# A change to a kernel

A Trainium2 kernel in raw Bass. Each change is traced through the code before it is run; then its result is given, and at the end why.

## The inputs

From the reference program:

~~~python
kernel_name = 'mk_prb_d2_jaxref_r8_fa9b73'
~~~

The reference program's inputs, by name, type and shape:

~~~text
L0_attn_x: float32 [4, 1024, 128]
L0_attn_Wqkv: float32 [128, 384]
L0_attn_bqkv: float32 [384]
L0_attn_Wout: float32 [128, 128]
L0_attn_bout: float32 [128]
L0_ffn_wqkv: float32 [24, 128]
L0_ffn_w1: float32 [8, 704, 128]
L0_ffn_w2: float32 [8, 128, 352]
L1_attn_W_in: float32 [128, 512]
L1_attn_conv_k: float32 [4, 128, 256]
L1_attn_conv_b: float32 [256]
L1_attn_W_x: float32 [256, 96]
L1_attn_W_dt: float32 [64, 256]
L1_attn_b_dt: float32 [256]
L1_attn_A_log: float32 [256, 16]
L1_attn_D: float32 [256]
L1_attn_W_out: float32 [256, 128]
L1_ffn_w_gate: float32 [352, 128]
L1_ffn_w_up: float32 [352, 128]
L1_ffn_w_down: float32 [128, 352]
~~~

## The kernel

This version passes the check below. Parts that the changes do not touch are left out, as marked.

~~~python
from contextlib import ExitStack
import numpy as np
import concourse.bass as bass
from concourse import mybir
F32 = mybir.dt.float32
BF16 = mybir.dt.bfloat16
I32 = mybir.dt.int32
U32 = mybir.dt.uint32
ALU = mybir.AluOpType
ACT = mybir.ActivationFunctionType
AX = mybir.AxisListType
P = 128
B, N = 4, 1024
TILES = N // P
HALF = N // 2
HEADS, DH = 16, 8
BAND = 64
NPAD = N + 2 * BAND
SETS = 4
HPS = HEADS // SETS
EXPERTS, F = 8, 352
CH = [(0, 128), (128, 128), (256, 96)]
DI, NST, DTR, TAPS = 256, 16, 64, 4
# ... lines 24 to 29 left out
def program(nc, x, Wqkv, bqkv, Wout, bout, wr, w1, w2, W_in, conv_k, conv_b, W_x, W_dt, b_dt, A_log, Dp, W_out,
# ... lines 31 to 33 left out
    b_d = nc.dram_tensor("b_d", [NST, N], F32, kind="Internal").ap()
    with ExitStack() as ctx:
        def sb(name, shape, dt=F32, where=ctx):
            return where.enter_context(nc.sbuf_tensor(name, shape, dt))
# ... lines 38 to 42 left out
        wout_s = sb("wout_s", [P, SETS, P])
# ... lines 44 to 48 left out
        wo2_s = sb("wo2_s", [P, 2, P])
        wguT = sb("wguT", [P, 2 * F])
        wdT = sb("wdT", [P, 3, P])
        sel = sb("sel", [96, 2 * NST], BF16)
        ident = sb("ident", [P, P])
# ... lines 54 to 64 left out
        D_s = sb("D_s", [P, 2])
        A_s = sb("A_s", [P, 2, NST])
# ... lines 67 to 70 left out
        x1 = sb("x1", [P, TILES, P])
        xq = sb("xq", [P, TILES, P])
# ... lines 73 to 77 left out
        sres = sb("sres", [P, 2, N])
        u = sb("u", [P, 2, N])
        delta = sb("delta", [P, 2, N])
        du = sb("du", [P, 2, N])
        bcp = sb("bcp", [96, N], BF16)
        carry = sb("carry", [P, 2, NST])
        x_in = sb("x_in", [P, TILES, P])
        xn0 = sb("xn0", [P, TILES, P])
# ... lines 86 to 97 left out
        with ExitStack() as sec:
            pt = [sb(f"pt{i}", [P, HPS, 2, P], F32, sec) for i in range(2)]
# ... lines 100 to 103 left out
            turned = sb("turned", [P, HALF], F32, sec)
            rden = sb("rden", [P, HALF // 32], F32, sec)
            att = sb("att", [P, SETS, N], F32, sec)
            xqT = [sb(f"xqT{i}", [P, P], F32, sec) for i in range(2)]
            tg = [sb(f"tg{i}", [P, F], F32, sec) for i in range(2)]
            hb = sb("hb", [P, TILES, F], F32, sec)
            tq = sb("tq", [P, 2 * F], F32, sec)
# ... lines 111 to 117 stand in the diff
            bc = sb("bc", [96, N], F32, sec)
            bch = [sb(f"bch{i}", [96, N], BF16, sec) for i in range(2)]
# ... lines 120 to 149 left out
        ps = ctx.enter_context(nc.psum_tensor("ps", [P, 8, 512], F32))
        def bank(i, n=1):
            return ps[:, i:i + n, :].rearrange("p a b -> p (a b)")
        S = {name: sem(name) for name in SIGNALS}
        S["st_in"] = [sem(f"st_in{i}") for i in range(STAGES)]
        S["b_in"] = [sem(f"b_in{i}") for i in range(RING)]
        block = ctx.enter_context(nc.Block())
        def nth(name, k):
            return k + 1 + CREDIT.get(name, 0)
        def settle(eng):
            eng.sem_inc(S["settled"], 1)
# ... lines 161 to 191 left out
        def rounder(b0, k):
# ... lines 193 to 198 stand in the diff
            chain(dve.tensor_reduce(am, src.rearrange("p (n k) -> p n k", k=BLK), AX.X, ALU.max, apply_absolute_value=True))
            chain(dve.tensor_scalar(am, am, 1.0 / 6.0, least, ALU.mult, ALU.max))
# ... lines 201 to 214 left out
        def _(sp):
# ... lines 216 to 263 left out
            def store_b(b1):
                sp.wait_ge(S["bc_r"], b1 * 3 + 1)
                settle(sp)
# ... lines 267 to 297 stand in the diff
                        sp.wait_ge(S["nmT_r"], nth("nmT_r", v))
# ... lines 299 to 305 left out
                        if s == 1:
                            for s2 in range(2, 4):
                                sp.wait_ge(S["pv_p"], nth("pv_p", (b0 * SETS + s2 - 2) * TILES + TILES - 1))
                                settle(sp)
                                for a in range(2):
# ... lines 311 to 323 stand in the diff
            n = 0
# ... lines 325 to 368 left out
            pool.memset(rows[:, BAND + N:NPAD], NEG).then_inc(S["rowset"], 1)
            for name, k in CREDIT.items():
# ... lines 371 to 415 stand in the diff
                quarters = [hb[:, 2 * k:2 * k + 2, :].rearrange("p i d -> p (i d)") for k in range(4)]
# ... lines 417 to 420 left out
                def over(k):
                    v = quarters[k]
                    pool.wait_ge(S["q_scale"], (b1 * 4 + k) * 3 + 3)
                    pool.tensor_tensor(blocks(v), blocks(v), each(rinv[:, k, :]), ALU.mult).then_inc(S["q_over"], 1)
                def back(k):
                    v, f = quarters[k], b1 * 4 + k
                    pool.wait_ge(S["q_round"], f * 3 + 3)
# ... lines 428 to 444 stand in the diff
            ctx.enter_context(nc.allow_non_contiguous_dma(reason="biases and per-channel constants, a few KB"))
# ... lines 446 to 580 left out
            def M(b0, b1):
                def silu(k):
# ... lines 583 to 588 left out
# ... lines 589 to 595 stand in the diff
                    act.wait_ge(S["h_s"], nth("h_s", 2 * (t - 1) + g))
                    act.activation(decay_bank(g), delta[:, g, tb * HALF:(tb + 1) * HALF], ACT.Exp,
                                   scale=A_s[:, g, n_:n_ + 1]).then_inc(S["dA_r"], 1)
                def keep(t, g):
                    if b1 is None or t >= NST:
                        return
                    act.wait_ge(S["h_s"], nth("h_s", 2 * (b1 * 2 * NST + t) + g))
                    act.copy(carry[:, g, t:t + 1], hs[g][t % 2][:, HALF - 1:HALF]).then_inc(S["carry_r"], 1)
                silu(0)
                decay(0, 0)
                decay(0, 1)
# ... lines 607 to 617 stand in the diff
                    act.wait_ge(S["nmT_p"], nth("nmT_p", v))
                    act.wait_ge(S["mp_out"], v * 16 + 1)
                    act.copy(nmT[:, :], bank(5).bitcast(BF16)[0:3 * HPS, :]).then_inc(S["nmT_r"], 1)
                def probs(s, i, par):
                    w = (b0 * SETS + s) * TILES + i
# ... lines 623 to 633 stand in the diff
# ... lines 634 to 636 left out
                            act.activation(tg[j][:, :], bank((6, 4)[j])[:, 0:F], ACT.Tanh, scale=0.5).then_inc(S["tg_r"], 1)
                        else:
                            act.wait_ge(S["hqT_p"], nth("hqT_p", f))
                            act.wait_ge(S["dn_p"], nth("dn_p", f - 2))
                            act.copy(hqT[j][:, 0:2, :], bank(5 - j)[:, 0:2 * P].rearrange("p (c t) -> p c t", c=2))
                            act.copy(hqT[j][0:96, 2, :], bank(5 - j)[0:96, 2 * P:3 * P]).then_inc(S["hqT_r"], 1)
# ... lines 643 to 648 stand in the diff
                    for i in range(TILES):
# ... lines 650 to 662 stand in the diff
                    ahead_std(ahead)
            sections(act, M, T, C)
        @block.tensor
        def _(pe):
# ... lines 667 to 711 left out
            def C(b0, b1):
# ... lines 713 to 790 left out
                if b1 is not None:
# ... lines 792 to 797 left out
                    if b0 is not None:
# ... lines 799 to 804 stand in the diff
# ... lines 805 to 814 left out
                def down(e, s):
# ... lines 816 to 819 left out
                    if s == 0:
                        pe.wait_ge(S["h_r"], nth("h_r", 3 * v + 2))
                        pe.wait_ge(S["o_r"], nth("o_r", v - 1))
                    for c, (f0, m) in enumerate(CH):
                        t = pe.matmul(bank(3)[:, s * P:(s + 1) * P], hT[e % 2][0:m, c, s * P:(s + 1) * P],
# ... lines 825 to 867 stand in the diff
                def scores_q(s, i):
                    if b0 is None:
                        return
                    pe.wait_ge(S["max_r"], nth("max_r", (b0 * SETS + s) * TILES + i - 2))
# ... lines 872 to 889 left out
                def down_turn(i):
# ... lines 891 to 895 left out
                    t.then_inc(S["hqT_p"], 1)
                def down(i):
                    f = b1 * TILES + i
# ... lines 899 to 914 stand in the diff
# ... lines 915 to 917 left out
                        if b1 is not None and s == 0:
                            gate(i)
# ... lines 920 to 925 stand in the diff
# ... lines 926 to 939 left out
                def second_pass(s):
# ... lines 941 to 965 left out
                    pe.wait_ge(S["mp_in"], (b0 * SETS + s + 1) * 16)
                    pe.wait_ge(S["max_r"], nth("max_r", (b0 * SETS + s // 2 * 2 + 1) * TILES + TILES - 1))
                    if b1 is not None and s == 0:
                        pe.wait_ge(S["hb_r"], nth("hb_r", b1 * TILES + TILES - 1))
# ... lines 970 to 977 stand in the diff
                            turn_max(s + 1)
# ... lines 979 to 990 stand in the diff
                    first_pass(s + 1)
                    second_pass(s)
                    second_pass(s + 1)
                if b0 is not None:
                    for h in range(2):
# ... lines 996 to 1004 stand in the diff
# ... lines 1005 to 1010 left out
            def chain(name, first):
                n = [0]
                def link(ins):
                    n[0] += 1
                    ins.then_inc(S[name], 1)
                    dve.wait_ge(S[name], first + n[0])
                return link, n
# ... lines 1018 to 1033 left out
            def ahead_spread(b):
                link, _ = chain("link2", b * 2)
                spread_of(0, x_in, b, link)
# ... lines 1037 to 1054 left out
            def C(b0, b1):
# ... lines 1056 to 1126 left out
                if b1 is not None:
                    for h in range(2):
# ... lines 1129 to 1132 left out
                        dve.tensor_tensor(du[:, :, h * HALF:(h + 1) * HALF], dh, u[:, :, h * HALF:(h + 1) * HALF], ALU.mult).then_inc(S["du_r"], 1)
# ... lines 1134 to 1136 left out
                    assert n0[0] == N_LINK0, n0
# ... lines 1138 to 1143 stand in the diff
                        return
# ... lines 1145 to 1151 left out
                    dve.tensor_tensor(hT[e % 2][0:m, k % 3, :], sa[k % 4][0:m, :], bank((2, 6)[k % 2])[0:m, :], ALU.mult).then_inc(S["h_r"], 1)
# ... lines 1153 to 1164 left out
                def scan(t, g):
                    if b1 is None:
                        return
                    if 2 <= t <= NST + 1:
                        dve.wait_ge(S["carry_r"], b1 * 2 * NST + 2 * (t - 2) + g + 1)
                    tb, n_ = divmod(t, NST)
                    t = (b1 * 2 + tb) * NST + n_
                    dve.wait_ge(S["dA_r"], 2 * t + g + 1)
                    dve.wait_ge(*product_made(b1 * 2 + tb, n_, g))
                    dve.tensor_tensor_scan(hs[g][n_ % 2][:, :], decay_bank(g), dBu[g][n_ % 2][:, :], carry[:, g, n_:n_ + 1] if tb else 0.0,
                                           ALU.mult, ALU.add).then_inc(S["h_s"], 1)
                def times_c(t, g):
                    if b1 is None:
                        return
                    tb, n_ = divmod(t, NST)
                    t = (b1 * 2 + tb) * NST + n_
                    dve.wait_ge(S["h_s"], nth("h_s", 2 * t + g))
                    dve.wait_ge(S["cc_p"], t + 1)
# ... lines 1183 to 1230 stand in the diff
                        return
                    dve.wait_ge(S["s1_p"], (b0 * SETS + s) * TILES + i + 1)
# ... lines 1233 to 1244 left out
                def scale_of(k):
                    link, _ = chain("q_scale", (b1 * 4 + k) * 3)
                    dve.wait_ge(S["hb_r"], nth("hb_r", b1 * TILES + 2 * k + 1))
                    scales(dve, link, quarter(k), amax[:, k, :], rinv[:, k, :], 2e-12)
                def round_off(k):
                    f = b1 * 4 + k
                    link, _ = chain("q_round", f * 3)
                    dve.wait_ge(S["q_over"], f + 1)
                    dve.wait_ge(S["q_done"], nth("q_done", 2 * (f - (1 if b0 is not None else 2))))
# ... lines 1254 to 1270 stand in the diff
                        maxima(s, i)
                        if b1 is not None and s == 0:
                            gated(i)
                        if b1 is not None and s == 2:
                            result(i)
                def split_max(s):
# ... lines 1277 to 1284 left out
                    dve.wait_ge(S["nm_rest"], v + 1)
# ... lines 1286 to 1337 stand in the diff
    "q_round", "den_r", "g_p", "a_p", "cc_p", "settled", "section", "h_s", "st_tr", "rowset",
# ... lines 1339 to 1341 left out
    "rexp_i", "rexp_o", "mg_t", "mg_c", "mg_p", "link2", "bc_p", "bc_r", "bh_r", "ex_r", "z_r", "gate_p", "gate_r", "qk_m", "two_i", "two_o", "sp_r", "h_r", "sa_r", "dA_r",
# ... lines 1343 to 1348 stand in the diff
        'L1_attn_D', 'L1_attn_W_out', 'L1_ffn_w_gate', 'L1_ffn_w_up', 'L1_ffn_w_down']
# ... lines 1350 to 1362 left out
~~~

## The check

Each version is built for the chip and then run in the instruction-level simulator with its race detector on. The run must end, and the outputs must be finite and agree with the reference within bounds. A version can fail by a data race, a semaphore race, a deadlock, NaN or inf, wrong values, a read of memory that it has not written, or a refusal by the build. The simulator fills memory that was never written with NaN and refuses most reads of bytes that still belong to an earlier tile. The race detector takes semaphore waits and drains, with what follows from them, as order. Queue order serves between TensorE's matmuls and transposes, except in the row-tile case below; on another engine it does not order a compute instruction's write after an earlier compute instruction's read, whatever the distance. It also counts as data races, when nothing orders them, two engines on one PSUM bank and 32-partition quadrant, reads included; two matmuls from different row tiles of one tiling mode into one bank and quadrant; and two Pool instructions in which different Q7 cores both read or both write the same 16 partitions, the cores being counted from each operand's start partition. A wait on an engine's compute instruction covers its earlier compute instructions. Most reads of SBUF or PSUM bytes last written under another tensor's name are refused, padding included.

## Change 1, to the kernel above

~~~diff
--- before.py
+++ after.py
@@ -111,7 +111,7 @@
             hqT = [sb(f"hqT{i}", [P, 3, P], F32, sec) for i in range(2)]
             amax = sb("amax", [P, 4, 2 * F // BLK], F32, sec)
             rinv = sb("rinv", [P, 4, 2 * F // BLK], F32, sec)
-            res = sb("res", [P, TILES, P], F32, sec)
+            hcT = sb("hcT", [P, 2, HALF], F32, sec)
         with ExitStack() as sec:
             xn1 = sb("xn1", [P, TILES, P], F32, sec)
             xnT1 = sb("xnT1", [P, TAPS - 1 + N], F32, sec)
@@ -193,6 +193,28 @@
             return tq[:, :] if b0 is not None or k % 2 == 0 else pt[0][:, :, :, :].rearrange("p h j q -> p (h j q)")[:, 0:2 * F]
         def decay_bank(g):
             return bank((5, 7)[g])
+        def sum_of(tb, g):
+            return y[g][:, :] if tb == 0 else du[:, g, 0:HALF]
+        late_h = [xn0[:, 4 * g:4 * g + 4, :].rearrange("p i d -> p (i d)") for g in range(2)]
+        def late_product(b0, n_, g):
+            if n_ % 2 == 0:
+                return delta[:, g, 0:HALF]
+            if b0 is None:
+                return pt[1][:, 2 * g:2 * g + 2, :, :].rearrange("p h j q -> p (h j q)")
+            return xq[:, 4 * g:4 * g + 4, :].rearrange("p i d -> p (i d)")
+        def late_output(n_, g):
+            return sres[:, g, 0:HALF] if n_ % 2 == 0 else hcT[:, g, :]
+        def late_b(b0, t):
+            k = t - EARLY
+            if b0 is None:
+                return att[:, k // 2, (k % 2) * HALF:(k % 2 + 1) * HALF]
+            if k < 2:
+                return att[:, 2, k * HALF:(k + 1) * HALF]
+            return hb[:, :, :].rearrange("p i d -> p (i d)")[:, (k - 2) * HALF:(k - 1) * HALF]
+        def late_banks(b0):
+            return (bank(6), bank(7)) if b0 is not None else (bank(0), bank(1))
+        def steps(e):
+            return range(e * EARLY // (2 * EXPERTS), (e + 1) * EARLY // (2 * EXPERTS))
         def product_made(w, n_, g):
             return S[("dBu0_r", "dBu1_r")[g]], nth("dBu0_r", w * NST + n_)
         def scales(dve, chain, src, am, ri, least):
@@ -267,31 +289,34 @@
                 sp.dma_start(b_d, bc[0:NST, :]).then_inc(S["b_out"], 16)
                 sp.wait_ge(S["b_out"], b1 * 16 + 16)
                 settle(sp)
-            def load_b(b1, t):
+            def load_b(b1, t, dst):
                 tb, n_ = divmod(t, NST)
                 w = b1 * 2 + tb
                 for g in range(2):
                     sp.wait_ge(*product_made(w, n_ - RING, g))
                     settle(sp)
-                sp.dma_start(bs[n_ % RING][:, :], b_d[n_:n_ + 1, tb * HALF:(tb + 1) * HALF].broadcast_to([P, HALF]))\
+                sp.dma_start(dst, b_d[n_:n_ + 1, tb * HALF:(tb + 1) * HALF].broadcast_to([P, HALF]))\
                     .then_inc(S["b_in"][n_ % RING], 16)
             def M(b0, b1):
                 if b1 is not None:
                     for t in range(RING):
-                        load_b(b1, t)
+                        load_b(b1, t, bs[t % RING][:, :])
                 if b0 is not None:
                     for s in range(2):
                         for a in range(2):
                             stack(a, s)
                 if b1 is not None:
-                    for t in range(RING, 2 * NST):
-                        load_b(b1, t)
+                    for t in range(RING, EARLY):
+                        load_b(b1, t, bs[t % RING][:, :])
                 if b0 is not None:
                     sp.wait_ge(S["stack_in"], b0 * 16 * 72 + 16 * 36)
                     settle(sp)
             def T(b0, b1, ahead):
                 if ahead is not None:
                     x_load(ahead)
+                if b1 is not None:
+                    for t in range(EARLY, EARLY + 2 if b0 is not None else 2 * NST):
+                        load_b(b1, t, late_b(b0, t))
                 for s in range(SETS):
                     if b0 is not None:
                         v = b0 * SETS + s
@@ -311,13 +336,19 @@
                                     stack(a, s2)
                                 sp.wait_ge(S["stack_in"], b0 * 16 * 72 + 16 * 18 * (s2 + 1))
                                 settle(sp)
-                if b1 is not None:
-                    sp.wait_ge(S["res_r"], nth("res_r", b1 * TILES + TILES - 1))
+                            if b1 is not None:
+                                sp.wait_ge(S["hqT_p"], nth("hqT_p", b1 * TILES + TILES - 1))
+                                settle(sp)
+                                for t in range(EARLY + 2, 2 * NST):
+                                    load_b(b1, t, late_b(b0, t))
+                if b1 is not None:
+                    sp.wait_ge(S["fin_r"], b1 + 1)
                     settle(sp)
                     dst = out[b1:b1 + 1, :, :] if isinstance(b1, int) else out[bass.ds(b1, 1), :, :]
-                    sp.dma_start(dst.rearrange("o (i p) d -> p (o i) d", p=P), res[:, :, :]).then_inc(S["o_out"], 16)
-                    sp.wait_ge(S["o_out"], b1 * 16 + 16)
-                    settle(sp)
+                    sp.dma_start(dst.rearrange("o (i p) d -> p (o i) d", p=P), x1[:, :, :]).then_inc(S["o_out"], 16)
+                    if b0 is None:
+                        sp.wait_ge(S["o_out"], b1 * 16 + 16)
+                        settle(sp)
             sections(sp, M, T, C)
         @block.gpsimd
         def _(pool):
@@ -371,45 +402,46 @@
                 pool.sem_inc(S[name], k)
             def C(b0, b1):
                 if b1 is not None:
+                    if not (isinstance(b1, int) and b1 == 0):
+                        pool.wait_ge(S["o_out"], b1 * 16)
+                        settle(pool)
                     pool.tensor_copy(x1[:, :, :], x0[:, :, :]).then_inc(S["x1_r"], 1)
                     pool.wait_ge(S["x1_r"], b1 + 1)
+            def add(b0, b1, t, g):
+                tb, n_ = divmod(t, NST)
+                if n_ == 0 or b0 is None:
+                    return
+                w = b1 * 2 + tb
+                pool.wait_ge(S["hc_r"], nth("hc_r", 2 * (w * NST + n_) + g))
+                if n_ == 1:
+                    pool.wait_ge(S["yy_r"], nth("yy_r", 2 * (w - 2) + g))
+                else:
+                    pool.wait_ge(S["y_r"], nth("y_r", 2 * (w * (NST - 1) + n_ - 2) + g))
+                o = sum_of(tb, g)
+                pool.tensor_tensor(o, hc[g][0][:, :] if n_ == 1 else o, hc[g][n_ % 2][:, :] if t < EARLY else late_output(n_, g), ALU.add)\
+                    .then_inc(S["y_r"], 1)
+            def make(b0, b1, t, g):
+                tb, n_ = divmod(t, NST)
+                w = b1 * 2 + tb
+                pool.wait_ge(S["b_in"][n_ % RING], 16 * (w * (NST // RING) + n_ // RING + 1))
+                pool.wait_ge(S["h_s"], nth("h_s", 2 * (w * NST + n_ - 2) + g))
+                pool.tensor_tensor(dBu[g][n_ % 2][:, :] if t < EARLY else late_product(b0, n_, g), du[:, g, tb * HALF:(tb + 1) * HALF],
+                                   bs[n_ % RING][:, :] if t < EARLY else late_b(b0, t), ALU.mult).then_inc(S[("dBu0_r", "dBu1_r")[g]], 1)
             def M(b0, b1):
                 if b1 is None:
                     return
-                def add(t, g):
-                    tb, n_ = divmod(t, NST)
-                    if n_ == 0 or b0 is None:
-                        return
-                    w = b1 * 2 + tb
-                    pool.wait_ge(S["hc_r"], nth("hc_r", 2 * (w * NST + n_) + g))
-                    if n_ == 1:
-                        pool.wait_ge(S["yy_r"], nth("yy_r", 2 * (w - 1) + g))
-                    else:
-                        pool.wait_ge(S["y_r"], nth("y_r", 2 * (w * (NST - 1) + n_ - 2) + g))
-                    pool.tensor_tensor(y[g][:, :], hc[g][0][:, :] if n_ == 1 else y[g][:, :], hc[g][n_ % 2][:, :], ALU.add)\
-                        .then_inc(S["y_r"], 1)
-                def make(t, g):
-                    if t >= 2 * NST:
-                        return
-                    tb, n_ = divmod(t, NST)
-                    w = b1 * 2 + tb
-                    pool.wait_ge(S["b_in"][n_ % RING], 16 * (w * (NST // RING) + n_ // RING + 1))
-                    pool.wait_ge(S["h_s"], nth("h_s", 2 * (w * NST + n_ - 2) + g))
-                    pool.tensor_tensor(dBu[g][n_ % 2][:, :], du[:, g, tb * HALF:(tb + 1) * HALF], bs[n_ % RING][:, :], ALU.mult)\
-                        .then_inc(S[("dBu0_r", "dBu1_r")[g]], 1)
                 for g in range(2):
-                    make(0, g)
-                for e in range(2 * EXPERTS):
+                    make(b0, b1, 0, g)
+                for t in range(EARLY):
                     for g in range(2):
-                        if e:
-                            add(2 * e - 1, g)
-                        make(2 * e + 1, g)
-                    for g in range(2):
-                        if e:
-                            add(2 * e, g)
-                        make(2 * e + 2, g)
+                        if t:
+                            add(b0, b1, t - 1, g)
+                        if t + 1 < EARLY:
+                            make(b0, b1, t + 1, g)
                 for g in range(2):
-                    add(2 * NST - 1, g)
+                    add(b0, b1, EARLY - 1, g)
+                if b0 is not None:
+                    pool.wait_ge(S["y_r"], nth("y_r", 2 * ((b1 * 2 + 1) * (NST - 1) + EARLY - 2 - NST) + 1))
             def T(b0, b1, ahead):
                 if b1 is None:
                     return
@@ -428,17 +460,37 @@
                     pool.tensor_tensor(v, v, rounder(b0, k), ALU.subtract).then_inc(S["q_done"], 1)
                     pool.wait_ge(S["q_done"], nth("q_done", 2 * f))
                     pool.tensor_tensor(blocks(v), blocks(v), each(amax[:, k, :]), ALU.mult).then_inc(S["q_done"], 1)
-                if b0 is not None:
+                def both(step, t):
+                    for g in range(2):
+                        step(b0, b1, t, g)
+                both(make, EARLY)
+                if b0 is not None:
+                    pool.wait_ge(S["xqT_p"], nth("xqT_p", b1 * TILES + TILES - 1))
+                    both(make, EARLY + 1)
                     for k in range(4):
                         over(k)
-                    for k in range(4):
+                    both(add, EARLY)
+                    back(0)
+                    back(1)
+                    both(add, EARLY + 1)
+                    back(2)
+                    back(3)
+                    both(make, EARLY + 2)
+                    both(make, EARLY + 3)
+                    for t in range(EARLY + 2, 2 * NST):
+                        for g in range(2):
+                            add(b0, b1, t, g)
+                            if t + 2 < 2 * NST:
+                                make(b0, b1, t + 2, g)
+                else:
+                    both(make, EARLY + 1)
+                    over(0)
+                    both(make, EARLY + 2)
+                    for k in range(3):
+                        over(k + 1)
                         back(k)
-                else:
-                    over(0)
-                    for k in range(4):
-                        if k < 3:
-                            over(k + 1)
-                        back(k)
+                        both(make, EARLY + 3 + k)
+                    back(3)
             sections(pool, M, T, C)
         @block.scalar
         def _(act):
@@ -589,7 +641,7 @@
                     act.wait_ge(S["h_r"], nth("h_r", v - 4))
                     act.activation(sa[k % 4][0:m, :], bank(k % 2)[0:m, :], ACT.Silu).then_inc(S["sa_r"], 1)
                 def decay(t, g):
-                    if b1 is None:
+                    if b1 is None or t >= EARLY:
                         return
                     tb, n_ = divmod(t, NST)
                     t = (b1 * 2 + tb) * NST + n_
@@ -607,11 +659,11 @@
                 for e in range(2 * EXPERTS):
                     for k in range(3 * e + 1, 3 * e + 4):
                         silu(k)
-                    for n_ in range(2 * e + 1, min(2 * e + 3, 2 * NST)):
-                        decay(n_, 0)
-                        keep(n_ - 1, 0)
-                        decay(n_, 1)
-                        keep(n_ - 1, 1)
+                    for t in steps(e):
+                        decay(t + 1, 0)
+                        keep(t, 0)
+                        decay(t + 1, 1)
+                        keep(t, 1)
             def T(b0, b1, ahead):
                 def minus_max(s):
                     v = b0 * SETS + s
@@ -623,11 +675,20 @@
                     act.wait_ge(S["s2_p"], w + 1)
                     act.wait_ge(S["pv_p"], nth("pv_p", w - 2))
                     act.activation(pt[par][:, :, :, :], bank(2 * par, 2), ACT.Exp, scale=float(DH) ** -0.5).then_inc(S["p_r"], 1)
+                def late_decay(t, g):
+                    if b1 is None:
+                        return
+                    n_ = t % NST
+                    w = (b1 * 2 + 1) * NST + n_
+                    act.wait_ge(S["h_s"], nth("h_s", 2 * w + g - 1))
+                    act.activation(late_banks(b0)[0], delta[:, g, HALF:N], ACT.Exp, scale=A_s[:, g, n_:n_ + 1]).then_inc(S["dA_r"], 1)
                 def first_pass(s):
                     if b1 is None:
                         return
                     for i in range(TILES):
                         j, f = i % 2, b1 * TILES + i
+                        if b0 is None and i < 6:
+                            late_decay(EARLY + i // 2, i % 2)
                         if s == 0:
                             act.wait_ge(S["xqT_p"], nth("xqT_p", f))
                             act.wait_ge(S["gu_p"], nth("gu_p", f - 2))
@@ -643,6 +704,9 @@
                 def gather(s, half):
                     act.wait_ge(S["pv_p"], nth("pv_p", (b0 * SETS + s) * TILES + 4 * half + 3))
                     act.copy(att[:, s, half * HALF:(half + 1) * HALF], bank(4 + half)).then_inc(S["o_c"], 1)
+                after = {(0, 1): (0, 1), (0, 5): (1, 0), (1, 0): (1, 1),
+                         (2, 0): (2, 1), (2, 2): (3, 0), (2, 4): (3, 1), (2, 6): (4, 0),
+                         (3, 0): (4, 1), (3, 2): (5, 0), (3, 4): (5, 1)}
                 def second_pass(s):
                     if b0 is None:
                         return
@@ -650,13 +714,25 @@
                         probs(s, i, i % 2)
                         if i == 0 and s % 2 == 0:
                             minus_max(s + 1)
+                        if (s, i) in after:
+                            k, g = after[s, i]
+                            late_decay(EARLY + k, g)
                         if i == 5:
                             gather(s, 0)
                     gather(s, 1)
+                if b0 is None:
+                    first_pass(0)
+                    for k in range(6, 12):
+                        late_decay(EARLY + k // 2, k % 2)
+                    first_pass(2)
+                    return
                 for s2 in (0, 2):
                     first_pass(s2)
-                    if b0 is not None:
-                        minus_max(s2)
+                    if b1 is not None:
+                        name = ("tgg_r", "res_r")[s2 // 2]
+                        act.wait_ge(S[name], nth(name, b1 * TILES + TILES - 2))
+                        late_decay(EARLY + s2, 0)
+                    minus_max(s2)
                     second_pass(s2)
                     second_pass(s2 + 1)
                 if ahead is not None:
@@ -799,6 +875,22 @@
                         pe.wait_ge(S["lo_r"], b0 * 2 + 2)
                     gates(1)
                     bc_less(1)
+            def spread_c(b1, t, o):
+                tb, n_ = divmod(t, NST)
+                w = (b1 * 2 + tb) * NST + n_
+                pe.wait_ge(S["hc_r"], nth("hc_r", 2 * (w - 1) + 1))
+                pe.matmul(o, sel[:, NST + n_:NST + n_ + 1].broadcast_to([96, P]),
+                          bcp[:, tb * HALF:(tb + 1) * HALF], start=True, stop=True).then_inc(S["cc_p"], 1)
+            def add(b0, b1, t):
+                if b0 is not None or t < 0:
+                    return
+                tb, n_ = divmod(t, NST)
+                for g in range(2):
+                    pe.wait_ge(S["hc_r"], nth("hc_r", 2 * ((b1 * 2 + tb) * NST + n_) + g))
+                    m = pe.matmul(bank(2 * tb + g), ident[:, :], hc[g][n_ % 2][:, :] if t < EARLY else late_output(n_, g),
+                                  start=(n_ == 0), stop=(n_ == NST - 1))
+                    if n_:
+                        m.then_inc(S["y_r"], 1)
             def M(b0, b1):
                 def up(k, gate):
                     if b0 is None or k >= 6 * EXPERTS:
@@ -825,43 +917,30 @@
                                       w2T[0:m, e, c, :], start=(c == 0), stop=(c == 2))
                     if s == 3:
                         t.then_inc(S["o_p"], 1)
-                def spread_c(t):
-                    if b1 is None:
-                        return
-                    tb, n_ = divmod(t, NST)
-                    t = (b1 * 2 + tb) * NST + n_
-                    pe.wait_ge(S["hc_r"], nth("hc_r", 2 * (t - 1) + 1))
-                    pe.matmul(bank(4), sel[:, NST + n_:NST + n_ + 1].broadcast_to([96, P]),
-                              bcp[:, tb * HALF:(tb + 1) * HALF], start=True, stop=True).then_inc(S["cc_p"], 1)
-                def add(t):
-                    if b0 is not None or t < 0:
-                        return
-                    tb, n_ = divmod(t, NST)
-                    for g in range(2):
-                        pe.wait_ge(S["hc_r"], nth("hc_r", 2 * ((b1 * 2 + tb) * NST + n_) + g))
-                        m = pe.matmul(bank(2 * tb + g), ident[:, :], hc[g][n_ % 2][:, :], start=(n_ == 0), stop=(n_ == NST - 1))
-                        if n_:
-                            m.then_inc(S["y_r"], 1)
                 for k in range(3):
                     up(k, 0)
                 for e in range(2 * EXPERTS):
+                    ts = steps(e) if b1 is not None else ()
                     up(3 * e, 1)
-                    spread_c(2 * e)
-                    add(2 * e - 1)
+                    if len(ts) > 0:
+                        spread_c(b1, ts[0], bank(4))
+                        add(b0, b1, ts[0] - 1)
                     up(3 * e + 3, 0)
                     if e:
                         down(e - 1, 0)
                         down(e - 1, 1)
                     up(3 * e + 1, 1)
-                    spread_c(2 * e + 1)
-                    add(2 * e)
+                    if len(ts) > 1:
+                        spread_c(b1, ts[1], bank(4))
+                        add(b0, b1, ts[1] - 1)
                     up(3 * e + 2, 1)
                     if e:
                         down(e - 1, 2)
                         down(e - 1, 3)
                     up(3 * e + 4, 0)
                     up(3 * e + 5, 0)
-                add(2 * NST - 1)
+                if b1 is not None:
+                    add(b0, b1, EARLY - 1)
                 for s in range(4):
                     down(2 * EXPERTS - 1, s)
             def T(b0, b1, ahead):
@@ -899,16 +978,28 @@
                     pe.wait_ge(S["hqT_r"], nth("hqT_r", f))
                     pe.wait_ge(S["res_r"], nth("res_r", f - 2))
                     o = bank(6 + i % 2)[:, 0:P]
-                    for g in range(2):
-                        pe.matmul(o, u[:, g, i * P:(i + 1) * P], wo2_s[:, g, :], start=(g == 0), stop=False)
+                    early = i < TILES // 2
+                    if early:
+                        for g in range(2):
+                            pe.matmul(o, u[:, g, i * P:(i + 1) * P], wo2_s[:, g, :], start=(g == 0), stop=False)
                     for c, (f0, m) in enumerate(CH):
-                        t = pe.matmul(o, hqT[i % 2][0:m, c, :], wdT[0:m, c, :], start=False, stop=(c == 2))
+                        t = pe.matmul(o, hqT[i % 2][0:m, c, :], wdT[0:m, c, :], start=(c == 0 and not early), stop=(c == 2))
                     t.then_inc(S["dn_p"], 1)
+                def late_down():
+                    pe.wait_ge(S["yg_r"], nth("yg_r", b1 * 4 + 3))
+                    pe.wait_ge(S["res_r"], nth("res_r", b1 * TILES + TILES - 2))
+                    for i in range(TILES // 2, TILES):
+                        for g in range(2):
+                            t = pe.matmul(bank(6)[:, (i % 4) * P:(i % 4 + 1) * P], u[:, g, i * P:(i + 1) * P], wo2_s[:, g, :],
+                                          start=(g == 0), stop=(g == 1))
+                    t.then_inc(S["ld_p"], 1)
                 def first_pass(s):
                     if s >= 2 and b0 is not None:
                         pe.wait_ge(S["stack_in"], b0 * 16 * 72 + 16 * 18 * (s + 1))
                         pe.wait_ge(S["p_r"], nth("p_r", (b0 * SETS + 1) * TILES + TILES - 1))
                         pe.wait_ge(S["o_c"], nth("o_c", (b0 * SETS + 1) * 2 + 1))
+                    if s == 2 and b0 is not None and b1 is not None:
+                        pe.wait_ge(S["hc_r"], nth("hc_r", 2 * ((b1 * 2 + 1) * NST + EARLY + 1 - NST) + 1))
                     if s == 0 and b1 is not None:
                         gate_turn(0)
                     for i in range(TILES):
@@ -920,6 +1011,10 @@
                             if i + 1 < TILES:
                                 gate_turn(i + 1)
                             gate_up(i)
+                        if b0 is None and i % 2 == 0:
+                            spread_c(b1, EARLY + i // 2, late_banks(b0)[1])
+                            if i:
+                                add(b0, b1, EARLY + i // 2 - 1)
                         if b1 is not None and s == 2:
                             down(i)
                         if s % 2 and i == 2:
@@ -970,8 +1065,11 @@
                     if b1 is not None and s == 2:
                         pe.wait_ge(S["hqT_r"], nth("hqT_r", b1 * TILES + TILES - 1))
                         pe.wait_ge(S["res_r"], nth("res_r", b1 * TILES + TILES - 1))
+                    late = {(0, 0): 0, (1, 0): 1, (2, 0): 2, (2, 4): 3, (3, 0): 4, (3, 4): 5}
                     scores_k(0)
                     for i in range(TILES):
+                        if b1 is not None and (s, i) in late:
+                            spread_c(b1, EARLY + late[s, i], late_banks(b0)[1])
                         if i + 1 < TILES:
                             scores_k(i + 1)
                         if i == 0 and s % 2 == 0:
@@ -979,12 +1077,17 @@
                         values(i)
                 if b0 is None:
                     first_pass(0)
+                    for t in range(EARLY + 4, 2 * NST):
+                        spread_c(b1, t, late_banks(b0)[1])
+                        add(b0, b1, t - 1)
+                    add(b0, b1, 2 * NST - 1)
                     pe.wait_ge(S["hb_r"], nth("hb_r", b1 * TILES + TILES - 1))
                     down_turn(0)
                     for i in range(TILES):
                         if i + 1 < TILES:
                             down_turn(i + 1)
                         down(i)
+                    late_down()
                     return
                 for s in (0, 2):
                     first_pass(s)
@@ -996,9 +1099,11 @@
                         pe.wait_ge(S["att_r"], nth("att_r", (b0 + 1) * 2 * SETS - 2 + h))
                         for i in range(4 * h, 4 * h + 4):
                             for s in range(SETS):
-                                t = pe.matmul(bank(6 + h)[:, (i % 4) * P:(i % 4 + 1) * P], att[:, s, i * P:(i + 1) * P], wout_s[:, s, :],
+                                t = pe.matmul(bank(h)[:, (i % 4) * P:(i % 4 + 1) * P], att[:, s, i * P:(i + 1) * P], wout_s[:, s, :],
                                               start=(s == 0), stop=(s == SETS - 1))
                         t.then_inc(S["wo_p"], 1)
+                        if h == 0 and b1 is not None:
+                            late_down()
             sections(pe, M, T, C)
         @block.vector
         def _(dve):
@@ -1138,6 +1243,15 @@
                 if b1 is not None:
                     dve.wait_ge(S["du_r"], b1 * 2 + 2)
                     assert n1[0] == N_LINK1, n1
+            def finish(b0, b1, tb):
+                w = b1 * 2 + tb
+                dve.wait_ge(S["y_r"], nth("y_r", 2 * (w + 1) * (NST - 1) - 1))
+                for g in range(2):
+                    uh = u[:, g, tb * HALF:(tb + 1) * HALF]
+                    dve.scalar_tensor_tensor(out=uh, in0=uh, scalar=D_s[:, g:g + 1], in1=sum_of(tb, g) if b0 is not None else bank(2 * tb + g),
+                                             op0=ALU.mult, op1=ALU.add).then_inc(S["yy_r"], 1)
+                    dve.wait_ge(S["yy_r"], nth("yy_r", w * 2 + g))
+                    dve.tensor_tensor(uh, uh, sres[:, g, tb * HALF:(tb + 1) * HALF], ALU.mult).then_inc(S["yg_r"], 1)
             def M(b0, b1):
                 def times_g(k):
                     if b0 is None:
@@ -1183,48 +1297,45 @@
                     k = (b1 * 2 + tb) * (NST - 1) + max(n_ - 2, 1) - 1 if n_ >= 2 else (b1 * 2 + tb - 1) * (NST - 1) + NST - 3 + n_
                     dve.wait_ge(S["y_r"], nth("y_r", 2 * k + g))
                     dve.tensor_tensor(hc[g][n_ % 2][:, :], hs[g][n_ % 2][:, :], bank(4), ALU.mult).then_inc(S["hc_r"], 1)
-                def finish(tb):
-                    if b1 is None:
-                        return
-                    w = b1 * 2 + tb
-                    dve.wait_ge(S["y_r"], nth("y_r", 2 * (w + 1) * (NST - 1) - 1))
-                    for g in range(2):
-                        uh = u[:, g, tb * HALF:(tb + 1) * HALF]
-                        dve.scalar_tensor_tensor(out=uh, in0=uh, scalar=D_s[:, g:g + 1], in1=y[g][:, :] if b0 is not None else bank(2 * tb + g), op0=ALU.mult, op1=ALU.add)\
-                            .then_inc(S["yy_r"], 1)
-                        dve.wait_ge(S["yy_r"], nth("yy_r", w * 2 + g))
-                        dve.tensor_tensor(uh, uh, sres[:, g, tb * HALF:(tb + 1) * HALF], ALU.mult).then_inc(S["yg_r"], 1)
-                for e in range(2 * EXPERTS):
-                    if b0 is None:
-                        for t in (2 * e, 2 * e + 1):
-                            for g in range(2):
-                                scan(t, g)
-                                times_c(t, g)
-                        if e == EXPERTS:
-                            finish(0)
-                        continue
-                    scan(2 * e, 0)
+                if b0 is None:
+                    for t in range(EARLY):
+                        for g in range(2):
+                            scan(t, g)
+                            times_c(t, g)
+                        if t == NST + 1:
+                            finish(b0, b1, 0)
+                for e in range(2 * EXPERTS if b0 is not None else 0):
+                    ts = steps(e) if b1 is not None else ()
+                    if len(ts) > 0:
+                        scan(ts[0], 0)
                     if e >= 2:
                         gather(e - 2)
-                    scan(2 * e, 1)
-                    times_c(2 * e, 0)
+                    if len(ts) > 0:
+                        scan(ts[0], 1)
+                        if len(ts) > 1:
+                            times_c(ts[0], 0)
                     times_g(3 * e)
-                    times_c(2 * e, 1)
+                    if len(ts) > 0:
+                        times_c(ts[0], 1 if len(ts) > 1 else 0)
                     times_g(3 * e + 1)
-                    scan(2 * e + 1, 0)
-                    scan(2 * e + 1, 1)
-                    times_c(2 * e + 1, 0)
+                    if len(ts) > 1:
+                        scan(ts[1], 0)
+                        scan(ts[1], 1)
+                        times_c(ts[1], 0)
+                    elif len(ts) > 0:
+                        times_c(ts[0], 1)
                     times_g(3 * e + 2)
-                    times_c(2 * e + 1, 1)
-                    if e == EXPERTS:
-                        finish(0)
+                    if len(ts) > 1:
+                        times_c(ts[1], 1)
+                    if b1 is not None and NST + 1 in ts:
+                        finish(b0, b1, 0)
                 gather(2 * EXPERTS - 2)
-                finish(1)
                 gather(2 * EXPERTS - 1)
                 if b0 is not None:
                     dve.wait_ge(S["o_r"], nth("o_r", b0 * 2 * EXPERTS + 2 * EXPERTS - 1))
                 if b1 is not None:
-                    dve.wait_ge(S["yg_r"], nth("yg_r", b1 * 4 + 3))
+                    dve.wait_ge(S["yg_r"], nth("yg_r", b1 * 4 + 1))
+                    dve.wait_ge(S["hc_r"], nth("hc_r", 2 * (b1 * 2 * NST + EARLY) - 1))
             def T(b0, b1, ahead):
                 def maxima(s, i):
                     if b0 is None:
@@ -1254,17 +1365,51 @@
                     rounding(dve, link, quarter(k), rounder(b0, k))
                 def result(i):
                     dve.wait_ge(S["dn_p"], nth("dn_p", b1 * TILES + i))
-                    dve.tensor_tensor(res[:, i, :], x1[:, i, :], bank(6 + i % 2)[:, 0:P], ALU.add).then_inc(S["res_r"], 1)
+                    dve.tensor_tensor(x1[:, i, :], x1[:, i, :], bank(6 + i % 2)[:, 0:P], ALU.add).then_inc(S["res_r"], 1)
+                def late_result():
+                    dve.wait_ge(S["ld_p"], b1 + 1)
+                    dve.wait_ge(S["res_r"], nth("res_r", b1 * TILES + TILES - 1))
+                    xa = x1[:, 4:8, :]
+                    dve.tensor_tensor(xa, xa, bank(6).rearrange("p (i d) -> p i d", i=4), ALU.add).then_inc(S["fin_r"], 1)
+                def late_scan(k, g):
+                    if b1 is None:
+                        return
+                    n_ = EARLY + k - NST
+                    w = b1 * 2 + 1
+                    t = w * NST + n_
+                    dve.wait_ge(S["dA_r"], 2 * t + g + 1)
+                    dve.wait_ge(*product_made(w, n_, g))
+                    dve.tensor_tensor_scan(late_h[g], late_banks(b0)[0], late_product(b0, n_, g), carry[:, g, n_:n_ + 1],
+                                           ALU.mult, ALU.add).then_inc(S["h_s"], 1)
+                def late_times_c(k, g):
+                    if b1 is None:
+                        return
+                    n_ = EARLY + k - NST
+                    w = b1 * 2 + 1
+                    t = w * NST + n_
+                    dve.wait_ge(S["h_s"], nth("h_s", 2 * t + g))
+                    dve.wait_ge(S["cc_p"], t + 1)
+                    dve.wait_ge(S["y_r"], nth("y_r", 2 * (w * (NST - 1) + n_ - 3) + g))
+                    dve.tensor_tensor(late_output(n_, g), late_h[g], late_banks(b0)[1], ALU.mult).then_inc(S["hc_r"], 1)
                 if b0 is None:
+                    def step(k):
+                        for g in range(2):
+                            late_scan(k, g)
+                            late_times_c(k, g)
                     for k in range(4):
+                        step(k)
                         gated(2 * k)
                         gated(2 * k + 1)
                         scale_of(k)
                         if k:
                             round_off(k - 1)
+                    step(4)
                     round_off(3)
+                    step(5)
+                    finish(b0, b1, 1)
                     for i in range(TILES):
                         result(i)
+                    late_result()
                     return
                 def first_pass(s):
                     for i in range(TILES):
@@ -1286,52 +1431,100 @@
                     dve.tensor_copy(nmp[:, :, 1, :], nmr[:, :, :]).then_inc(S["nm_mid"], 1)
                     dve.wait_ge(S["nm_mid"], v + 1)
                     dve.tensor_tensor(nmp[:, :, 2, :], nmr[:, :, :], nmp[:, :, 1, :], ALU.subtract).then_inc(S["nm_lo"], 1)
-                def second_pass(s):
-                    if b1 is not None and s == 0:
-                        for k in range(4):
-                            scale_of(k)
-                    for half in range(2):
-                        if b0 is not None:
-                            v = (b0 * SETS + s) * 2 + half
-                            o = att[:, s, half * HALF:(half + 1) * HALF]
-                            link, _ = chain("den_r", v * 3)
-                            dve.wait_ge(S["o_c"], nth("o_c", v))
-                            dve.wait_ge(S["att_r"], nth("att_r", v - 1))
-                            link(dve.transpose(turned[:, :], o))
-                            link(dve.reciprocal(rden[:, :], turned[:, :].rearrange("p (b c) -> p b c", c=32)[:, :, DH]))
-                            link(dve.transpose(turned[:, :].rearrange("p (b c) -> p b c", c=32),
-                                               rden[:, :].unsqueeze(2).broadcast_to([P, HALF // 32, 32])))
-                            dve.tensor_tensor(o, o, turned[:, :], ALU.mult).then_inc(S["att_r"], 1)
-                        if b1 is not None and s < 2:
-                            round_off(2 * s + half)
+                def share(s, half):
+                    v = (b0 * SETS + s) * 2 + half
+                    o = att[:, s, half * HALF:(half + 1) * HALF]
+                    link, _ = chain("den_r", v * 3)
+                    dve.wait_ge(S["o_c"], nth("o_c", v))
+                    dve.wait_ge(S["att_r"], nth("att_r", v - 1))
+                    link(dve.transpose(turned[:, :], o))
+                    link(dve.reciprocal(rden[:, :], turned[:, :].rearrange("p (b c) -> p b c", c=32)[:, :, DH]))
+                    link(dve.transpose(turned[:, :].rearrange("p (b c) -> p b c", c=32),
+                                       rden[:, :].unsqueeze(2).broadcast_to([P, HALF // 32, 32])))
+                    dve.tensor_tensor(o, o, turned[:, :], ALU.mult).then_inc(S["att_r"], 1)
+                def second_passes_1():
+                    late_scan(0, 0)
+                    if b1 is not None:
+                        scale_of(0)
+                        scale_of(1)
+                    late_scan(0, 1)
+                    late_times_c(0, 0)
+                    if b1 is not None:
+                        scale_of(2)
+                        scale_of(3)
+                    late_times_c(0, 1)
+                    share(0, 0)
+                    if b1 is not None:
+                        round_off(0)
+                    late_scan(1, 0)
+                    share(0, 1)
+                    if b1 is not None:
+                        round_off(1)
+                    late_times_c(1, 0)
+                    late_scan(1, 1)
+                    late_times_c(1, 1)
+                    share(1, 0)
+                    if b1 is not None:
+                        round_off(2)
+                    share(1, 1)
+                    if b1 is not None:
+                        round_off(3)
+                def second_passes_2():
+                    late_scan(2, 0)
+                    if ahead is not None:
+                        dve.wait_ge(S["x_in"], ahead * 16 + 16)
+                        settle(dve)
+                        ahead_spread(ahead)
+                    late_times_c(2, 0)
+                    late_scan(2, 1)
+                    late_times_c(2, 1)
+                    late_scan(3, 0)
+                    late_times_c(3, 0)
+                    late_scan(3, 1)
+                    share(2, 0)
+                    late_times_c(3, 1)
+                    late_scan(4, 0)
+                    late_times_c(4, 0)
+                    share(2, 1)
+                    late_scan(4, 1)
+                    late_times_c(4, 1)
+                    late_scan(5, 0)
+                    late_times_c(5, 0)
+                    late_scan(5, 1)
+                    late_times_c(5, 1)
+                    share(3, 0)
+                    if b1 is not None:
+                        finish(b0, b1, 1)
+                    share(3, 1)
                 for s in (0, 2):
                     first_pass(s)
                     split_max(s)
                     first_pass(s + 1)
                     split_max(s + 1)
-                    if s == 2 and ahead is not None:
-                        dve.wait_ge(S["x_in"], ahead * 16 + 16)
-                        settle(dve)
-                        ahead_spread(ahead)
-                    second_pass(s)
-                    second_pass(s + 1)
+                    if s == 0:
+                        second_passes_1()
+                    else:
+                        second_passes_2()
                 if ahead is not None:
                     ahead_normalise(ahead)
                 if b0 is not None:
                     for h in range(2):
                         dve.wait_ge(S["wo_p"], b0 * 2 + h + 1)
                         xa = x0[:, 4 * h:4 * h + 4, :]
-                        dve.tensor_tensor(xa, xa, bank(6 + h).rearrange("p (i d) -> p i d", i=4), ALU.add).then_inc(S["x0_r"], 1)
+                        dve.tensor_tensor(xa, xa, bank(h).rearrange("p (i d) -> p i d", i=4), ALU.add).then_inc(S["x0_r"], 1)
+                        if h == 0 and b1 is not None:
+                            late_result()
                     dve.wait_ge(S["x0_r"], b0 * 2 + 2)
             sections(dve, M, T, C)
 N_W = 22
 STAGES = 6
 N_CST = 26
 RING = 4
+EARLY = 26
 N_LINK0 = 18
 N_LINK1 = 11
 CREDIT = {"pv_p": 2, "p_r": 2, "max_r": 2, "att_r": 2, "o_c": 2, "nmT_p": 1, "nmT_r": 1, "mp_out": 1, "xqT_r": 2, "gu_p": 2, "tgg_r": 2, "q_done": 2, "hb_r": 2,
-          "hqT_r": 2, "dn_p": 2, "res_r": 2, "sa_r": 2, "h_r": 4, "o_r": 1, "hc_r": 4, "y_r": 4, "yy_r": 2,
+          "hqT_r": 2, "dn_p": 2, "res_r": 2, "sa_r": 2, "h_r": 4, "o_r": 1, "hc_r": 4, "y_r": 4, "yy_r": 4,
           "yg_r": 2, "dBu0_r": 4, "dBu1_r": 4, "h_s": 4}
 SIGNALS = (
     "std0_r", "std1_r", "xn0_r", "xn1_r", "link0", "link1", "dBu0_r", "dBu1_r", "ln0", "ln1", "q_scale",
@@ -1343,6 +1536,7 @@
     "nmT_p", "s2_p", "p_r", "xqT_p", "gu_p", "xqT_r", "gt_p", "hb_r", "tg_r", "hqT_p", "dn_p", "hqT_r", "o_c",
     "q_w", "xs_pad", "rt_p", "v_p", "rt_r", "v_r", "dt_p", "o_r", "o_p", "max_r", "s1_p", "tgg_r", "nm_lo",
     "att_r", "wo_p", "stz", "wg_in", "x0_in", "dl_r", "du_r", "carry_r", "yg_r", "nm_hi", "nm_rest", "nm_mid", "x0_r",
+    "fin_r", "ld_p",
 )
 _INS = ['L0_attn_x', 'L0_attn_Wqkv', 'L0_attn_bqkv', 'L0_attn_Wout', 'L0_attn_bout', 'L0_ffn_wqkv', 'L0_ffn_w1', 'L0_ffn_w2',
         'L1_attn_W_in', 'L1_attn_conv_k', 'L1_attn_conv_b', 'L1_attn_W_x', 'L1_attn_W_dt', 'L1_attn_b_dt', 'L1_attn_A_log',
~~~

### Trace

1. Hunks in order.
- Allocation: `res` [P,8,128] becomes `hcT` [P,2,512], both 4096 bytes per partition.
- Helpers: `sum_of` (y/du), `late_h` (xn0), `late_product` (delta, pt[1], xq), `late_output` (sres, hcT), `late_b` (att, hb), `late_banks` (6,7 or 0,1), `steps`.
- SP: `load_b` takes a destination. Loads 26..31 move to T, and output leaves from x1 after `fin_r`.
- Pool: x1 copy waits `o_out`, `add`/`make` become shared, M stops at 25, T takes 26..31.
- ACT: `late_decay` and the `after` table.
- PE: shared `spread_c`/`add`, `late_down` with `ld_p`, wout moves to `bank(h)`.
- DVE: `finish(1)`, `late_scan`, `late_times_c`, `late_result` and `share` in T.
- Constants: EARLY 26, `yy_r` credit 4, two new semaphores.

2. Do the M trips total 26? `steps(0)` is range(0,1), `steps(1)` is range(1,3), `steps(8)` is range(13,14), `steps(15)` is range(24,26). ACT issues decay 0 first, then t+1, stopping at 25. Pool makes 0..25 and, with `b0`, adds 1..15 and 17..25. DVE finally waits `hc_r` at `2 * (b1 * 2 * NST + EARLY) - 1`, the g=1 product of t=25. The counts agree.

3. Does the second sum in du collide? Pool first writes du[0:512] at t=17, after `hc_r` of t=17. That implies product 17 and all earlier makes, the readers of that half. For w=0, g=0, `nth("yy_r", -4)` = -4+1+4 = 1, covered by the credit of 4. For w=1 it is 3. The next batch waits for the same half's finish two windows earlier. This closes.

4. `late_h[g]` is one buffer with a DVE write after a DVE read. After k=0, `late_scan(1, 0)` follows `share(0, 0)`, whose `den_r` chain waits cover both k=0 products. For `late_scan(3, 0)`, ACT's decay (29,0) waits `h_s` for scan (28,1), issued after `late_times_c(2, 0)`. For (3,1) the wait is on scan (29,0), after `late_times_c(2, 1)`. The same holds through k=5 and in `step(k)`. These accesses are ordered among themselves.

5. xn0 has another possible user. `ahead_spread(ahead)` sits between `late_scan(2, 0)` and `late_times_c(2, 0)`. It calls `spread_of(0, x_in, b, link)`, with two link counts per batch. If that helper squares into xn0 as scratch, it overwrites the live `late_h[0]` with no wait on the scan. Its body is left out, so this stays open.

6. PSUM with both layers. ACT's first late write to bank 6 waits `tgg_r` index 6, the last even gate tile. Before the third window it waits `res_r` index 6, the last bank 6 result. PE enters pass 2 only after `hc_r` for n_=11, g=1, hence after the k=1 reads of 6 and 7. Later decays wait for the previous scan and `spread_c` waits for the previous `hc_r`. `bank(h)` for wout follows PE's own waits on every `p_r` through `values(7)`, so ACT has left banks 0 and 1. Closed.

7. Output buffers. sres[0:512] is free because DVE ends M with `yg_r` at `b1 * 4 + 1`. Each reuse waits `y_r` with n_-3, the sum of n_-2. delta's low half is rewritten after `h_s` of t-2. xq is rewritten only after `xqT_p` index 7. att slot 2 is refilled by gather(2,0) after decay (28,0), which waits scan (27,1), hence make 27. hb is loaded after `hqT_p` index 7, and its last slice ends at 2048 of 2816 elements.

8. Can SP, blocked on `hqT_p`, close a cycle? Stacks 2 and 3 are already issued. PE reaches that transpose in pass 2 before needing the set 2 `mp_in`. Pool's makes 28 and 29 follow back(3), and DVE round_off(3) precedes second_passes_2. At (2,4) PE issues spread 29 after `hc_r` of 28, while ACT at (2,2) needs only scan (28,1). The tail (3,4) needs scan (31,0), fed at (3,2). No cycle.

9. The b0 None order: DVE step(3) needs product 29, issued after back(0), which needs round_off(0) in block k=1. Step 4 needs product 30 after back(1), step 5 needs 31 after back(2). All are produced earlier. Sums stay in banks 2 and 3 while gates use others as far as printed, and late banks 0 and 1 follow finish(0). No deadlock.

10. x1 output: `late_down` waits `yg_r` 3, and `late_result` waits `ld_p` and `res_r` 7. SP waits `fin_r`, and Pool's next copy waits `o_out >= b1 * 16`. The last trip waits for 16 more. Closed.

11. What did the removed `finish(1)` carry out of M? It waited for every `y_r`. With b0 None, PE ends M with `add(b0, b1, EARLY - 1)`, reading hc[g][1] for t=25. DVE's new wait covers only `hc_r`, the producer. Pool's new `y_r` wait is under `if b0 is not None`. No printed engine waits for this PE read at the section's end.

12. What follows at once? SP `load_b(b1, 26, ...)`, which writes att, itself waits only for product 22. Pool make 27 writes pt[1] after scan 25 and its load. Neither waits for PE's t=25 sum. att and pt belong to a scoped stack whose bytes later scopes reuse. If hc is in such a scope over these bytes, and the section signal is plain like `settle`, a PE read and a DMA or Pool write are unordered. A sequencer-only increment does not by itself signal completion of prior engine work, as the Trainium skill's PSUM page states. Allocation of hc and the body of `sections` are left out.

13. Weighing: window arithmetic, bank reuse and queue order close. The two open places are the uncovered final PE sum on leaving M with b0 None, and xn0 under `ahead_spread`. Both would surface as unordered accesses. The replacement of every M buffer by a late one suggests that M scratch shares bytes with T. The forecast is a data race, held weakly because the deciding allocation and barrier are not printed.

Verdict before the run: it fails with a data race (chance of passing: 49 in 100).

### Result

The version failed with a data race.

~~~text
RaceCondition: Single-core race (core 0)
WRITE(ps) without proper synchronization with prior op WRITE(ps) which is Activation instruction #1044, but this WRITE is only synchronized with Activation instructions through #1043.
Prior Instruction I-5531 : ACT Activation wait:S[h_s]>=259 out=[dt.float32@ps_set:[[4096, 128], [1, 512]]] in=[dt.float32@delta_set+1536:[[2048, 128], [1, 512]], 0, dt.float32@A_s_set+31:[[32, 128], [1, 1]], 0] func=ActivationFunctionType.Exp  update:S[dA_r]++1
Current Instruction I-5533 : ACT Activation wait:S[h_s]>=248 out=[dt.float32@ps_set:[[4096, 128], [1, 512]]] in=[dt.float32@delta_set+512:[[2048, 128], [1, 512]], 0, dt.float32@A_s_set+10:[[32, 128], [1, 1]], 0] func=ActivationFunctionType.Exp  update:S[dA_r]++1
~~~

## Trying a fix

Both lines are ACT writes to PSUM. The prior one reads A_s+31 and delta+1536: `g` 1, `n_` 15, step 31. The current one reads A_s+10 and delta+512: `g` 0, `n_` 10, step 26. With credit 4, `h_s` 259 is 2w+5 and 248 is 2w+4, so w is 127 and 122, both batch 3, the section without `b0`. Step 26 is therefore issued after step 31. The added `if b0 is None and i < 6:` in ACT's `first_pass` ignores `s`; `first_pass(0)`, the loop 6 to 11, then `first_pass(2)` repeat decays 26 to 28. The repeat's old count leaves #1044 uncovered. These six decays must be issued only when `s` is 0; a wait would merely order surplus writes and `dA_r` increments. PE's similar branch runs only under `first_pass(0)`.

~~~diff
--- before.py
+++ after.py
@@ -688,5 +688,5 @@
                     for i in range(TILES):
                         j, f = i % 2, b1 * TILES + i
-                        if b0 is None and i < 6:
+                        if b0 is None and s == 0 and i < 6:
                             late_decay(EARLY + i // 2, i % 2)
                         if s == 0:
~~~

ACT then issues each of the twelve late decays once: six in `first_pass(0)`, six in the following loop, none in `first_pass(2)`. `dA_r` rises by twelve, as the twelve scans expect. No wait, buffer or space total changes. The remaining risk is a fault in the last section's tail that the first error hid: `late_down`, `late_result` or the final store. Their printed waits on `yg_r`, `res_r`, `ld_p` and `fin_r` close, so a pass is likely. Chance of passing: 87 in 100.

The patched version passed the check.

The pass confirms that the six repeated decays caused the failure, and no further fault showed in the tail; the patched version was not run on a chip. For the check the patch cures the fault and gives up nothing of the change. The forecast's "No wait, buffer or space total changes" is not exact: six waits go with the six calls. Leaving the call out of `first_pass` and issuing all twelve from one loop would need the interleaving with DVE's `step` and `gated` and with PE checked anew.

## Why change 1 failed

The deciding rule is the check as stated: order comes from waits and drains, and among one engine's compute instructions queue order serves only between TensorE's matmuls and transposes, except in the row-tile case. Before the change `first_pass` held no decay. Every decay stood in section M, issued once, behind a wait for the scan of the step before. The repeats wait on counts already met. The first one is therefore also not ordered behind the last scan's read of `late_banks(b0)[0]` on DVE; the run stopped before that showed. The other five follow ACT's wait on `hqT_p`, and PE raises `hqT_p` only after its wait on the last `hc_r`, so they come after that read.

On a chip. This kernel was not run on a chip.

The trace in hindsight. The forecast of a data race was right, but for a wrong cause: the trace named an uncovered PE sum and xn0, never the repeated decays. No step counted ACT's `late_decay` calls in the `b0 is None` path. Step 9 covered that path only for DVE, Pool and PE.

Step 13 is false where it says "window arithmetic, bank reuse and queue order close": in the section without `b0` the code has ACT issue 18 late decays where 12 are due, and bank 0 is rewritten without order.

The doubts of steps 5, 11 and 12 rested on left-out lines (`spread_of`, `sections`, the place of `hc`). The patched version keeps all the lines that they questioned and passes, so the check finds no race there.

To carry over, for the check. When a helper that is called for several values of `s` gains a new call meant for one of them, list the calls over every invocation on each branch and compare the total with the number of consumers. Test each repeated wait threshold against those already met.
